# A change to a kernel

A Trainium2 kernel in raw Bass. Each change is traced through the code before it is run; then its result is given, and at the end why.

## The inputs

The reference program's inputs, by name, type and shape:

~~~text
L0_attn_h: float32 [2, 2048, 256]
L0_attn_gamma: float32 [256]
L0_attn_beta: float32 [256]
L0_attn_Wq: float32 [256, 1024]
L0_attn_bq: float32 [1024]
L0_attn_Wk: float32 [256, 1024]
L0_attn_bk: float32 [1024]
L0_attn_Wv: float32 [256, 1024]
L0_attn_bv: float32 [1024]
L0_attn_Wo: float32 [1024, 256]
L0_attn_bo: float32 [256]
L0_ffn_w_gate: int32 [768, 256]
L0_ffn_w_up: int32 [768, 256]
L0_ffn_w_down: int32 [256, 768]
~~~

## The kernel

This version passes the check below. Parts that the changes do not touch are left out, as marked.

~~~python
from contextlib import ExitStack
import concourse.bass as bass
from concourse import mybir
ALU = mybir.AluOpType
ACT = mybir.ActivationFunctionType
AX = mybir.AxisListType
F32 = mybir.dt.float32
F32R = mybir.dt.float32r
BF16 = mybir.dt.bfloat16
I32 = mybir.dt.int32
P = 128
BATCH, SEQ, DM = 2, 2048, 256
HEADS, DK = 16, 64
HID = 768
PAIRS = HEADS // 2
TT = SEQ // P
KC = DM // P
MC = HID // P
QKV = 3 * P
TG = 4
GROUPS = TT // TG
OC = HEADS * DK // P
SCALE = DK ** -0.5
DEQ = 1.0 / 127.0
EPS = 1e-5
MASKED = -1e30
ROWS = 2 * TT
COUPLES = ROWS // 2
def postln_block_kernel(nc, h, gamma, beta, wqkv, bqkv, wo, bo, wgate_t, wup_t, wdown_t,
                        cos, sin, ident, ident2, mask, attn, out):
    with ExitStack() as ctx:
        def sb(name, shape, dt):
            return ctx.enter_context(nc.sbuf_tensor(name, shape, dt))
        def sem(name):
            return ctx.enter_context(nc.semaphore(name))
# ... lines 36 to 53 left out
        with ExitStack() as ctx_attn:
            def sba(name, shape, dt):
                return ctx_attn.enter_context(nc.sbuf_tensor(name, shape, dt))
# ... lines 57 to 75 left out
        def split_sb(name, n):
            t = sb(name, [P, 2, n], F32R)
            return [t[:, 0, :], t[:, 1, :]]
# ... lines 79 to 97 left out
        with ExitStack() as ctx_ps:
            s_ps = ctx_ps.enter_context(nc.psum_tensor("s_ps", [P, 4, 512], F32))
            t_ps = ctx_ps.enter_context(nc.psum_tensor("t_ps", [P, 3, 512], F32))
            o_ps = ctx_ps.enter_context(nc.psum_tensor("o_ps", [P, 512], F32))
        s_bank = [s_ps[:, i, :] for i in range(4)]
        gu_ps = ctx.enter_context(nc.psum_tensor("gu_ps", [P, 4, 512], F32))
        y_ps = ctx.enter_context(nc.psum_tensor("y_ps", [P, TG * DM], F32))[:, :]
        z_ps = ctx.enter_context(nc.psum_tensor("z_ps", [P, TG * DM], F32))[:, :]
# ... lines 106 to 118 left out
        a_hi = sem("a_hi")
        a_lo = sem("a_lo")
        w_in = sem("w_in")
        w_hi = sem("w_hi")
        w_lo = sem("w_lo")
        qkv_done = sem("qkv_done")
        qkv_copied = sem("qkv_copied")
        v_hi = sem("v_hi")
        v_lo = sem("v_lo")
        biased = sem("biased")
        rope_mul = sem("rope_mul")
        roped = sem("roped")
        b_scaled = sem("b_scaled")
        b_in = [sem(f"b_in{i}") for i in range(2)]
        qk_turned = sem("qk_turned")
        qk_hi_done = sem("qk_hi_done")
        qk_lo_done = sem("qk_lo_done")
        scored = sem("scored")
        max_part = sem("max_part")
# ... lines 138 to 142 left out
        pv_done = sem("pv_done")
        o_out = sem("o_out")
        o_turned = sem("o_turned")
        r_sum = sem("r_sum")
# ... lines 147 to 171 left out
        x_lo = sem("x_lo")
        gate_up = sem("gate_up")
        silu_done = sem("silu_done")
        hid_done = sem("hid_done")
        hid_hi = sem("hid_hi")
        hid_lo = sem("hid_lo")
        z_done = sem("z_done")
        tile_done = sem("tile_done")
        out_stored = sem("out_stored")
        MUL, TURN_QK, EXP, TURN, PV, FIN = 4, 2, -1, -2, -4, -6
        order = [(0, t) for t in range(TT)] + [(1, t) for t in range(TT)]
        def row(j):
            return order[j % ROWS]
        def row_units(j):
            return [(j, u) for u in range(row(j)[1] // 4 + 1)]
        def width(x):
            return min(4, row(x[0])[1] + 1 - 4 * x[1])
        NU = sum(len(row_units(j)) for j in range(ROWS))
        assert NU % 4 == 0
        def units_to(j):
            return NU * (j // ROWS) + sum(len(row_units(a)) for a in range(j % ROWS + 1))
        def unit_no(x):
            return units_to(x[0] - 1) + x[1]
        NPART = sum(len(row_units(j)) for j in range(ROWS) if len(row_units(j)) > 1)
        def parts_to(j):
            return NPART * (j // ROWS) + sum(len(row_units(a)) for a in range(j % ROWS + 1)
                                             if len(row_units(a)) > 1)
        class Steps:
            def __init__(self, kind):
                self.rows = range(0 if kind == "first" else -ROWS, ROWS if kind == "last" else 2 * ROWS)
                self.steps = range(-MUL if kind == "first" else 0, ROWS - FIN if kind == "last" else ROWS)
            def tile(self, i, stage):
                return [i + stage] if i + stage in self.rows else []
            def units(self, i, stage):
                return row_units(i + stage) if i + stage in self.rows else []
            def couple(self, i, stage):
                return [(i + stage) // 2] if i + stage in self.rows else []
            def final(self, i):
                return self.couple(i, FIN) if i % 2 == 0 else []
        WEIGHTS_A, WEIGHTS_B, BIAS_A, BIAS_B = TT - 2, 2 * TT - 4, TT + 4, 4
        FIRST, MIDDLE, LAST = Steps("first"), Steps("middle"), Steps("last")
        ring = []
        for i in range(ROWS):
            tr = [("turn",) + x for x in MIDDLE.units(i, TURN)]
            ring += tr[0:1] + [("out", 2 * c, 0) for c in MIDDLE.final(i)] + [("mul", i + MUL, 0)]
            ring += tr[1:2] + [("qk", i + TURN_QK, 0)] + tr[2:4]
        while len(ring) % 3:
            ring.append(None)
        slots = {x: n for n, x in enumerate(ring) if x}
        ring_step = {"turn": -TURN, "out": -FIN, "mul": -MUL, "qk": -TURN_QK}
        def slot(x):
            kind, j, u = x
            pairs = (j + ring_step[kind]) // ROWS
            return slots[(kind, j - pairs * ROWS, u)] + pairs * len(ring)
        def bank(kind, j, u=0):
            return t_ps[:, slot((kind, j, u)) % 3, :]
        def use_before(seq, x):
            n = slot(x) - 3
            while True:
                pairs, y = n // len(ring), ring[n % len(ring)]
                if y is not None:
                    y = (y[0], y[1] + pairs * ROWS, y[2])
                    if y[1] in seq.rows:
                        return y
                    if y[1] + ring_step[y[0]] < seq.steps[0]:
                        return None
                n -= 3
        block = ctx.enter_context(nc.Block())
        @block.sync
        def _(sp):
            for dst, src in ((cos_sb[:, :, :], cos), (sin_sb[:, :, :], sin), (id_f[:, :], ident),
                             (id_2[:, :], ident2), (id_b[:, :], mask[0]), (mask_b[:, :], mask[1]),
                             (gam[:, :], gamma),
                             (bet[:, :], beta)):
                sp.dma_start(dst, src).then_inc(const_in, 16)
            sp.wait_ge(primed, 1)
            with sp.Fori(0, BATCH) as b:
# ... lines 249 to 251 left out
                def load_w(cols):
                    for j in range(3):
                        sp.dma_start(w_raw[:, :, j, :],
                                     wqkv[j, :, bass.ds(cols, P)].rearrange("(k p) n -> p k n", p=P))\
                          .then_inc(w_in, 16)
                def load_b(head, cols):
                    here = slice(head * DK, (head + 1) * DK)
                    for j in range(3):
                        sp.dma_start(b_qkv[:, j, here],
                                     bqkv[j, bass.ds(cols, DK)].partition_broadcast(P)).then_inc(b_in[head], 16)
                load_w(0)
                load_b(0, 0)
                load_b(1, DK)
                def pair(pr, last):
                    it = b * PAIRS + pr
                    split = sp.snap(it * 4 + 4)
                    biases_used = [sp.snap(it * ROWS + TT), sp.snap(it * ROWS + 2 * TT)]
                    divided = [sp.snap(it * COUPLES + COUPLES // 2), sp.snap(it * COUPLES + COUPLES)]
                    cols = [sp.snap(pr * P), sp.snap(pr * P + DK)]
                    next_cols = [sp.snap(pr * P + P), sp.snap(pr * P + (P + DK))]
                    all_stored = sp.snap(b * (16 * PAIRS) + (16 * PAIRS + 16))
                    all_projected = sp.snap(it * ROWS + ROWS)
                    if not last:
                        sp.wait_ge(w_lo, split)
                        load_w(next_cols[0])
                    for head in range(2):
                        if not last:
                            sp.wait_ge(biased, biases_used[head])
                            load_b(head, next_cols[head])
                        elif head == 1:
                            sp.wait_ge(qkv_done, all_projected)
                            for dst, src, k in ((wo_raw, wo, OC), (wg_raw, wgate_t, KC), (wu_raw, wup_t, KC),
                                                (wd_raw, wdown_t, MC)):
                                if dst is wd_raw:
                                    sp.wait_ge(o_stored[0], all_stored)
                                sp.dma_start(dst.rearrange("p (k n) -> p k n", k=k),
                                             src.rearrange("(k p) n -> p k n", p=P)).then_inc(cw_in, 16)
                        sp.wait_ge(normed, divided[head])
                        sp.dma_start(attn[bass.ds(b, 1), :, bass.ds(cols[head], DK)]
# ... lines 291 to 297 left out
                sp.dma_start(bo_sb[:, :], bo.partition_broadcast(P)).then_inc(bo_in, 16)
                def load_o(rows):
                    sp.dma_start(o_all, attn[bass.ds(b, 1), bass.ds(rows, TG * P), :]
                                 .rearrange("a (t p) n -> p (a t) n", p=P)).then_inc(o_in, 16)
                def load_h(rows):
                    sp.dma_start(h_g.rearrange("p (t d) -> p t d", t=TG),
                                 h[bass.ds(b, 1), bass.ds(rows, TG * P), :]
                                 .rearrange("a (t p) d -> p (a t) d", p=P)).then_inc(hg_in, 16)
                def store_out(rows):
                    sp.dma_start(out[bass.ds(b, 1), bass.ds(rows, TG * P), :]
                                 .rearrange("a (t p) d -> p (a t) d", p=P),
                                 out_g.rearrange("p (t d) -> p t d", t=TG)).then_inc(out_stored, 16)
                load_o(0)
                load_h(0)
                with sp.Fori(0, GROUPS - 1) as g:
                    c = b * GROUPS + g
                    turned_o, added, done = sp.snap(c * OC + OC), sp.snap(c + 1), sp.snap(c + 2)
                    rows, next_rows = sp.snap(g * (TG * P)), sp.snap(g * (TG * P) + TG * P)
                    sp.wait_ge(c_turned, turned_o)
                    load_o(next_rows)
                    sp.wait_ge(x_added, added)
                    load_h(next_rows)
                    sp.wait_ge(tile_done, done)
                    store_out(rows)
                last_done = sp.snap(b * GROUPS + GROUPS + 1)
                sp.wait_ge(tile_done, last_done)
                store_out((GROUPS - 1) * TG * P)
            sp.wait_ge(out_stored, 16 * BATCH * GROUPS + 16)
            for head in range(2):
                sp.wait_ge(o_stored[head], 16 * BATCH * PAIRS + 16)
        @block.gpsimd
        def _(pool):
            pool.wait_ge(const_in, 16 * 8)
            def tile(n, head, t):
                x = qkv_f[t % 4]
                here = slice(head * DK, (head + 1) * DK)
                pool.wait_ge(qkv_copied, n + 1)
                nc.gpsimd.tensor_tensor(x[:, :, :], x[:, :, :], b_qkv[:, :, here], ALU.add).then_inc(biased, 1)
                pool.wait_ge(biased, n + 1)
                pool.wait_ge(roped, 2 * n + 8)
                x4 = x[:, 0:2, :].rearrange("p v (a d) -> p (v a) d", a=2)
                nc.gpsimd.tensor_tensor(rope_s[:, :, :].rearrange("p v (a d) -> p (v a) d", a=2), x4,
                                        sin_sb[:, t, :].unsqueeze(1).broadcast_to([P, 4, DK // 2]),
                                        ALU.mult).then_inc(rope_mul, 1)
                pool.wait_ge(rope_mul, 2 * n + 1)
                nc.gpsimd.tensor_tensor(x4, x4, cos_sb[:, t, :].unsqueeze(1).broadcast_to([P, 4, DK // 2]),
                                        ALU.mult).then_inc(rope_mul, 1)
                pool.wait_ge(rope_mul, 2 * n + 2)
                pool.wait_ge(qk_turned, n + 1)
                half = DK // 2
                for a, op in ((0, ALU.subtract), (1, ALU.add)):
                    c = x[:, 0:2, a * half:(a + 1) * half].unsqueeze(2).broadcast_to([P, 2, 2, half])
                    s = rope_s[:, :, (1 - a) * half:(2 - a) * half].unsqueeze(2).broadcast_to([P, 2, 2, half])
                    nc.gpsimd.tensor_tensor(rope_d[t % 2][:, :, :, a * half:(a + 1) * half], c, s, op)\
                      .then_inc(roped, 1)
                pool.wait_ge(v_hi, n + 1)
                nc.gpsimd.tensor_tensor(v_st[:, t, head, 1, :], x[:, 2, :], v_st[:, t, head, 0, :].bitcast(F32),
                                        ALU.subtract).then_inc(v_lo, 1)
            with pool.Fori(0, BATCH * PAIRS) as it:
                for j in range(ROWS):
                    head, t = row(j)
                    if t == 0:
                        pool.wait_ge(b_scaled, it * 2 + (head + 1))
                    tile(it * ROWS + j, head, t)
        @block.scalar
        def _(act):
            act.wait_ge(const_in, 16 * 8)
            act.wait_ge(primed, 1)
            with act.Fori(0, BATCH) as b:
                act.wait_ge(out_stored, b * (16 * GROUPS) + 16)
                act.wait_ge(a_eps, b + 1)
                nc.scalar.activation(std[:, :], mv[:, :, 1], ACT.Sqrt).then_inc(a_std, 1)
                for i in range(KC * GROUPS):
# ... lines 371 to 376 left out
                    act.wait_ge(a_affine, b * 8 + (i + 1))
                    nc.scalar.activation(hn[:, 0, k, 512 * g:512 * (g + 1)], hn_f[i % 2], ACT.Copy)\
                      .then_inc(a_hi, 1)
                def weights(n, head):
                    act.wait_ge(w_in, n * 48 + 48)
                    wh = w_hl[:, 0, :, :].rearrange("p k (j n) -> p k j n", j=3)
                    here = slice(head * DK, (head + 1) * DK)
                    nc.scalar.activation(wh[:, :, 0, here], w_raw[:, :, 0, here], ACT.Copy, scale=SCALE)\
                      .then_inc(w_hi, 1)
                    nc.scalar.activation(wh[:, :, 1:3, here], w_raw[:, :, 1:3, here], ACT.Copy).then_inc(w_hi, 1)
                def bias(n, head):
                    act.wait_ge(b_in[head], n * 48 + 48)
                    here = slice(head * DK, (head + 1) * DK)
                    nc.scalar.activation(b_qkv[:, 0, here], b_qkv[:, 0, here], ACT.Copy, scale=SCALE)\
                      .then_inc(b_scaled, 1)
                def run(seq, it):
                    def copy_qkv(j):
                        n = it * ROWS + j
                        act.wait_ge(qkv_done, n + 1)
                        act.wait_ge(v_lo, n + 1)
                        act.wait_ge(roped, n * 2 + 2)
                        nc.scalar.activation(qkv_f[j % 4][:, :, :], bank("mul", j)[:, 0:3 * DK]
                                             .rearrange("p (j d) -> p j d", j=3), ACT.Copy).then_inc(qkv_copied, 1)
                    def copy_v(j):
                        head, t = row(j)
                        act.wait_ge(biased, it * ROWS + (j + 1))
                        nc.scalar.activation(v_st[:, t, head, 0, :], qkv_f[j % 4][:, 2, :], ACT.Copy).then_inc(v_hi, 1)
                    def qk_hi_part(j):
                        head, t = row(j)
                        act.wait_ge(qk_turned, it * ROWS + (j + 3))
                        nc.scalar.activation(qk_hi[:, head:4:2, t * P:(t + 1) * P],
                                             bank("qk", j)[:, 0:2 * P].rearrange("p (v n) -> p v n", v=2), ACT.Copy)\
                          .then_inc(qk_hi_done, 1)
                    def hi_part(x):
                        j, u = x
                        n, t = width(x), row(j)[1]
                        if j - 4 in seq.rows:
                            act.wait_ge(pv_done, it * COUPLES + (j // 2 - 1))
                        act.wait_ge(turned, it * NU + (unit_no(x) + 1))
                        nc.scalar.activation(
                            pt_hi[:, (j // 2) % 2, 4 * u:4 * u + n, (t % 2) * P:(t % 2 + 1) * P],
                            bank("turn", j, u)[:, 0:n * P].rearrange("p (k q) -> p k q", k=n), ACT.Copy)\
                          .then_inc(p_hi, 1)
                    def exp_part(x):
                        j, u = x
                        head, t = row(j)
                        w = width(x) * P
                        act.wait_ge(maxed, it * ROWS + (j + 1))
                        if j - 2 in seq.rows and u == 0:
                            act.wait_ge(turned, it * NU + units_to(j - 2))
                        nc.scalar.activation(probs[:, j % 2, 512 * u:512 * u + w],
                                             s_bank[unit_no(x) % 4][:, 0:w], ACT.Exp,
                                             bias=nmax[:, j % 2:j % 2 + 1],
                                             accum_out=rsum[:, head * TT + t, u:u + 1]).then_inc(exped, 1)
                    def copy_out(c):
                        act.wait_ge(pv_done, it * COUPLES + (c + 1))
                        if 2 * c - 2 in seq.rows:
                            act.wait_ge(o_turned, it * COUPLES + c)
                        nc.scalar.activation(o_sum[:, :], o_ps[:, 0:2 * P], ACT.Copy).then_inc(o_out, 1)
                    for i in seq.steps:
                        tr, ex = seq.units(i, TURN), seq.units(i, EXP)
                        for k in range(4):
                            for x in tr[k:k + 1]:
                                hi_part(x)
                            for x in ex[k:k + 1]:
                                exp_part(x)
                            if k == 0:
                                for j in seq.tile(i, MUL - 1):
                                    copy_v(j)
                                for j in seq.tile(i, MUL):
                                    copy_qkv(j)
                            if k == 1:
                                for j in seq.tile(i, TURN_QK):
                                    qk_hi_part(j)
                        if i % 2 == 1:
                            for c in seq.couple(i, PV):
                                copy_out(c)
                        if i == BIAS_B:
                            bias(it, 1)
                        if seq is not LAST:
                            if i == WEIGHTS_A:
                                act.wait_ge(qkv_done, it * ROWS + TT)
                                weights(it + 1, 0)
                            if i == WEIGHTS_B:
                                act.wait_ge(qkv_done, it * ROWS + 2 * TT)
                                weights(it + 1, 1)
                            if i == BIAS_A:
# ... lines 464 to 468 left out
                with act.Fori(1, PAIRS - 1) as pr:
                    run(MIDDLE, b * PAIRS + pr)
                run(LAST, b * PAIRS + (PAIRS - 1))
                act.wait_ge(cw_in, b * 64 + 64)
                for dst, raw in ((wo_hl, wo_raw), (wg_hl, wg_raw), (wu_hl, wu_raw), (wd_hl, wd_raw)):
                    nc.scalar.activation(dst[0], raw, ACT.Copy).then_inc(cw_hi, 1)
                def attn_hi(c):
                    for k in range(OC):
                        act.wait_ge(c_turned, c * OC + (k + 1))
                        nc.scalar.activation(o_t[0][:, 512 * k:512 * (k + 1)], gu_bank[k % 4], ACT.Copy)\
                          .then_inc(c_hi, 1)
                def root(n):
                    act.wait_ge(ln_eps, n + 1)
                    nc.scalar.activation(std[:, 0:TG], mv[:, 0:TG, 1], ACT.Sqrt).then_inc(ln_std, 1)
                def ffn_hi(c):
                    act.wait_ge(ln_rows, c * TG + TG)
                    nc.scalar.activation(x1_keep, x1_g, ACT.Copy).then_inc(x_kept, 1)
                    for k in range(KC):
                        act.wait_ge(x_turned, c * KC + (k + 1))
# ... lines 488 to 511 left out
        def _(dve):
            nc.vector.memset(rsum[:, :, :], 0.0).then_inc(ones_ready, 1)
            nc.vector.memset(rstd[:, 0:1], 0.0).then_inc(qk_turned, 2)
            nc.vector.memset(rstd[:, 1:2], 0.0).then_inc(v_lo, 4)
            nc.vector.memset(rstd[:, 2:3], 0.0).then_inc(roped, 8)
            nc.vector.memset(nmax[:, 1:2], 0.0).then_inc(tile_done, 1)
            nc.vector.memset(rinv[:, :], 0.0).then_inc(out_stored, 16)
# ... lines 519 to 522 left out
            with dve.Fori(0, BATCH) as b:
# ... lines 524 to 530 left out
                dve.wait_ge(a_aggr, b * (TT + 1) + (TT + 1))
                nc.vector.tensor_scalar(mv[:, :, 1], mv[:, :, 1], EPS, None, ALU.add).then_inc(a_eps, 1)
                dve.wait_ge(a_std, b + 1)
                nc.vector.reciprocal(rstd[:, :], std[:, :]).then_inc(a_rstd, 1)
# ... lines 535 to 544 left out
                def weights(n, head):
                    dve.wait_ge(w_in, n * 48 + 48)
                    dve.wait_ge(w_hi, n * 4 + (2 * head + 2))
                    wv = w_hl[:, :, :, :].rearrange("p a k (j n) -> p a k j n", j=3)
                    here = slice(head * DK, (head + 1) * DK)
                    nc.vector.scalar_tensor_tensor(
                        wv[:, 1, :, 0, here], w_raw[:, :, 0, here], SCALE, wv[:, 0, :, 0, here].bitcast(F32),
                        ALU.mult, ALU.subtract).then_inc(w_lo, 1)
                    nc.vector.tensor_tensor(
                        wv[:, 1, :, 1:3, here], w_raw[:, :, 1:3, here], wv[:, 0, :, 1:3, here].bitcast(F32),
                        ALU.subtract).then_inc(w_lo, 1)
                def run(seq, it):
                    def qk_lo_part(j):
                        head, t = row(j)
                        here = slice(t * P, (t + 1) * P)
                        src = bank("qk", j)
                        dve.wait_ge(qk_hi_done, it * ROWS + (j + 1))
                        nc.vector.tensor_tensor(k_lo[:, head, here], src[:, P:2 * P],
                                                qk_hi[:, 2 + head, here].bitcast(F32), ALU.subtract)\
                          .then_inc(qk_lo_done, 1)
                        nc.vector.tensor_tensor(qk_hi[DK:P, head, here], src[DK:P, 0:P],
                                                qk_hi[DK:P, head, here].bitcast(F32), ALU.subtract)\
                          .then_inc(qk_lo_done, 1)
                    def unit_max(x):
                        j, u = x
                        n = len(row_units(j))
                        if j - 2 in seq.rows and u == 0:
                            dve.wait_ge(exped, it * NU + units_to(j - 2))
                        dve.wait_ge(scored, it * NU + (unit_no(x) + 1))
                        scores = s_bank[unit_no(x) % 4][:, 0:width(x) * P]
                        if n == 1:
                            nc.vector.tensor_reduce(nmax[:, j % 2:j % 2 + 1], scores, AX.X, ALU.max, negate=True)\
                              .then_inc(maxed, 1)
                            return
                        nc.vector.tensor_reduce(nmax_part[:, j % 2, u:u + 1], scores, AX.X, ALU.max, negate=True)\
                          .then_inc(max_part, 1)
                        if u == n - 1:
                            dve.wait_ge(max_part, it * NPART + parts_to(j))
                            nc.vector.tensor_reduce(nmax[:, j % 2:j % 2 + 1], nmax_part[:, j % 2, 0:n],
                                                    AX.X, ALU.min).then_inc(maxed, 1)
                    def lo_part(x):
                        j, u = x
                        n, t = width(x), row(j)[1]
                        dve.wait_ge(p_hi, it * NU + (unit_no(x) + 1))
                        here = (slice(None), (j // 2) % 2, slice(4 * u, 4 * u + n),
                                slice((t % 2) * P, (t % 2 + 1) * P))
                        nc.vector.tensor_tensor(
                            pt_lo[here], bank("turn", j, u)[:, 0:n * P].rearrange("p (k q) -> p k q", k=n),
                            pt_hi[here].bitcast(F32), ALU.subtract).then_inc(p_lo, 1)
                    def invert(c):
                        head, t = row(2 * c)
                        rows = slice(head * TT + t, head * TT + t + 2)
                        nc.vector.tensor_reduce(rtot[:, rows], rsum[:, rows, :], AX.X, ALU.add).then_inc(r_sum, 1)
                        dve.wait_ge(r_sum, it * COUPLES + (c + 1))
                        nc.vector.reciprocal(rinv[:, rows], rtot[:, rows]).then_inc(r_inv, 1)
                    def divide(c):
                        head, t = row(2 * c)
                        rows = slice(head * TT + t, head * TT + t + 2)
                        if t == 0:
                            dve.wait_ge(o_stored[head], it * 16 + 16)
                        dve.wait_ge(o_turned, it * COUPLES + (c + 1))
                        dve.wait_ge(r_inv, it * COUPLES + (c + 1))
                        nc.vector.tensor_tensor(
                            o_norm[:, t:t + 2, head * DK:(head + 1) * DK],
                            bank("out", 2 * c)[:, 0:2 * DK].rearrange("p (a d) -> p a d", a=2),
                            rinv[:, rows].unsqueeze(2).broadcast_to([P, 2, DK]), ALU.mult).then_inc(normed, 1)
                    for i in seq.steps:
                        tr, sc = seq.units(i, TURN), seq.units(i, 0)
                        for k in range(4):
                            for x in tr[k:k + 1]:
                                lo_part(x)
                            for x in sc[k:k + 1]:
                                unit_max(x)
                            if k == 0:
                                for c in seq.final(i):
                                    divide(c)
                            if k == 1:
                                for j in seq.tile(i, TURN_QK):
                                    qk_lo_part(j)
                        if i % 2 == 0:
                            for c in seq.couple(i, PV):
                                invert(c)
                        if seq is not LAST:
                            if i == WEIGHTS_A:
# ... lines 629 to 634 left out
                with dve.Fori(1, PAIRS - 1) as pr:
                    run(MIDDLE, b * PAIRS + pr)
                run(LAST, b * PAIRS + (PAIRS - 1))
                for n, (dst, raw) in enumerate(((wo_hl, wo_raw), (wg_hl, wg_raw), (wu_hl, wu_raw),
# ... lines 639 to 641 left out
                def attn_lo(c):
                    for k in range(OC):
                        dve.wait_ge(c_hi, c * OC + (k + 1))
                        nc.vector.tensor_tensor(o_t[1][:, 512 * k:512 * (k + 1)], gu_bank[k % 4],
                                                o_t[0][:, 512 * k:512 * (k + 1)].bitcast(F32), ALU.subtract)\
                          .then_inc(c_lo, 1)
                def norm(x, n, rows_done):
# ... lines 649 to 654 left out
                    dve.wait_ge(ln_stats, n * (2 * TG + 1) + (2 * TG + 1))
                    nc.vector.tensor_scalar(mv[:, 0:TG, 1], mv[:, 0:TG, 1], EPS, None, ALU.add).then_inc(ln_eps, 1)
                    dve.wait_ge(ln_std, n + 1)
                    nc.vector.reciprocal(rstd[:, 0:TG], std[:, 0:TG]).then_inc(ln_rstd, 1)
# ... lines 659 to 663 left out
                def first_norm(c, n, first):
                    dve.wait_ge(hg_in, c * 16 + 16)
                    dve.wait_ge(y_done, c + 1)
                    if not first:
                        dve.wait_ge(x_kept, c)
                        dve.wait_ge(x_turned, c * KC)
                    nc.vector.scalar_tensor_tensor(x1_g, h_g, 2.0, y_ps, ALU.mult, ALU.add).then_inc(x_added, 1)
                    dve.wait_ge(x_added, c + 1)
                    if first:
                        dve.wait_ge(bo_in, c * 4 + 16)
                    x3 = x1_g.rearrange("p (t d) -> p t d", t=TG)
                    nc.vector.tensor_tensor(x3, x3, bo_sb[:, :].unsqueeze(1).broadcast_to([P, TG, DM]),
                                            ALU.add).then_inc(x_biased, 1)
                    dve.wait_ge(x_biased, c + 1)
                    norm(x1_g, n, ln_rows)
# ... lines 679 to 697 left out
                def second_norm(c, n):
                    dve.wait_ge(z_done, c + 1)
                    dve.wait_ge(x_kept, c + 1)
                    dve.wait_ge(out_stored, c * 16 + 16)
                    nc.vector.scalar_tensor_tensor(out_g, z_ps, DEQ, x1_keep, ALU.mult, ALU.add)\
                      .then_inc(z_added, 1)
                    dve.wait_ge(z_added, c + 2)
                    norm(out_g, n, out_rows)
                    dve.wait_ge(out_rows, c * TG + TG)
                    nc.vector.memset(pause[:, :], 0.0).then_inc(tile_done, 1)
# ... lines 708 to 718 left out
        def _(pe):
            def product(dst, lhs, rhs, first=True, last=True):
                nc.tensor.matmul(dst, lhs[0], rhs[0], start=first, stop=False)
                nc.tensor.matmul(dst, lhs[1], rhs[0], start=False, stop=False)
                return nc.tensor.matmul(dst, lhs[0], rhs[1], start=False, stop=last)
# ... lines 724 to 726 left out
            with pe.Fori(0, BATCH) as b:
# ... lines 728 to 737 left out
                def run(seq, it):
                    def ring_free(kind, j, u=0):
                        y = use_before(seq, (kind, j, u))
                        if y is None:
                            return
                        kind, j, u = y
                        if kind == "turn":
                            pe.wait_ge(p_lo, it * NU + (unit_no((j, u)) + 1))
                        elif kind == "out":
                            pe.wait_ge(normed, it * COUPLES + (j // 2 + 1))
                        elif kind == "mul":
                            pe.wait_ge(qkv_copied, it * ROWS + (j + 1))
                        else:
                            pe.wait_ge(qk_lo_done, it * (2 * ROWS) + (2 * j + 2))
                    def multiply(j):
                        head, t = row(j)
                        ring_free("mul", j)
                        if t == 0:
                            pe.wait_ge(w_lo, it * 4 + (4 * (j // ROWS) + 2 * head + 2))
                        here = slice(t * P, (t + 1) * P)
                        for k in range(KC):
                            last = product(bank("mul", j)[:, 0:3 * DK], [hn[:, a, k, here] for a in range(2)],
                                           [w_hl[:, a, k, :].rearrange("p (j h d) -> p j h d", j=3, h=2)[:, :, head, :]
                                            for a in range(2)], first=(k == 0), last=(k == KC - 1))
                        last.then_inc(qkv_done, 1)
                    def turn_qk(j):
                        ring_free("qk", j)
                        pe.wait_ge(roped, it * (2 * ROWS) + (2 * j + 10))
                        for v in range(2):
                            last = nc.tensor.transpose(bank("qk", j)[:, v * P:(v + 1) * P],
                                                       rope_d[j % 2][:, v, :, :].rearrange("p a d -> p (a d)"),
                                                       id_f[:, :])
                        last.then_inc(qk_turned, 1)
                    def scores(x):
                        j, u = x
                        head, t = row(j)
                        q = qk_hi[:, head, t * P:(t + 1) * P]
                        n = unit_no(x)
# ... lines 776 to 780 left out
                        if n >= 4 or seq is not FIRST:
                            pe.wait_ge(exped, it * NU + (n - 3))
                        nc.tensor.matmul(dst, q, qk_hi[:, 2 + head, k0:k0 + w], start=True, stop=False)
                        last = nc.tensor.matmul(dst, q, k_lo[:, head, k0:k0 + w], start=False, stop=not diag)
                        if diag:
                            last = nc.tensor.matmul(dst[:, w - P:w], id_b[:, :], mask_b[:, :],
                                                    start=False, stop=True)
                        last.then_inc(scored, 1)
                    def turn_probs(x):
                        j, u = x
                        ring_free("turn", j, u)
                        pe.wait_ge(exped, it * NU + (unit_no(x) + 1))
                        for k in range(width(x)):
                            last = nc.tensor.transpose(bank("turn", j, u)[:, k * P:(k + 1) * P],
                                                       probs[:, j % 2, (4 * u + k) * P:(4 * u + k + 1) * P],
                                                       id_f[:, :])
                        last.then_inc(turned, 1)
                    def pv_part(c, half, part):
                        head, t0 = row(2 * c)
                        n = t0 + 2
                        e = 4 * half + part
                        if e == 0:
                            pe.wait_ge(p_lo, it * NU + units_to(2 * c + 1))
                            pe.wait_ge(v_lo, it * ROWS + (2 * c + 6))
                            if 2 * c - 2 in seq.rows:
                                pe.wait_ge(o_out, it * COUPLES + c)
                        for k in range(e * n // 8, (e + 1) * n // 8):
                            c0 = P if k == n - 1 else 0
                            v = v_st[:, k, head, :, :].rearrange("p a d -> p (a d)")
                            for src in (pt_hi, pt_lo):
                                last = nc.tensor.matmul(o_ps[:, c0:2 * P], v, src[:, c % 2, k, c0:2 * P],
                                                        start=(k == 0 and src is pt_hi),
                                                        stop=(k == n - 1 and src is pt_lo),
                                                        skip_group_check=True)
                        if e == 7:
                            last.then_inc(pv_done, 1)
                    def turn_out(c):
                        ring_free("out", 2 * c)
                        pe.wait_ge(o_out, it * COUPLES + (c + 1))
                        for a in range(2):
                            last = nc.tensor.matmul(bank("out", 2 * c)[:, a * DK:(a + 1) * DK],
                                                    o_sum[:, a * P:(a + 1) * P], id_2[:, :],
                                                    start=True, stop=True)
                        last.then_inc(o_turned, 1)
                    if seq is FIRST:
                        pe.wait_ge(a_lo, b * 8 + 8)
                    for i in seq.steps:
                        tr, sc = seq.units(i, TURN), seq.units(i, 0)
                        for k in range(4):
                            for x in tr[k:k + 1]:
                                turn_probs(x)
                            if k == 0:
                                for c in seq.final(i):
                                    turn_out(c)
                            for c in seq.couple(i, PV):
                                pv_part(c, i % 2, k)
                            if k == 0:
                                for j in seq.tile(i, MUL):
                                    multiply(j)
                            if k == 1:
                                for j in seq.tile(i, TURN_QK):
                                    turn_qk(j)
                            for x in sc[k:k + 1]:
                                scores(x)
                run(FIRST, b * PAIRS)
                with pe.Fori(1, PAIRS - 1) as pr:
                    run(MIDDLE, b * PAIRS + pr)
                run(LAST, b * PAIRS + (PAIRS - 1))
                def project_out(c):
                    for t in range(TG):
                        for k in range(OC):
                            last = product(y_ps[:, t * DM:(t + 1) * DM],
                                           [x[:, 512 * k + t * P:512 * k + (t + 1) * P] for x in o_t],
                                           [x[:, k * DM:(k + 1) * DM] for x in wo_hl],
                                           first=(k == 0), last=(k == OC - 1))
                    last.then_inc(y_done, 1)
                def turn_attn(c):
                    pe.wait_ge(o_in, c * 16 + 16)
                    for k in range(OC):
                        if k >= 4:
                            pe.wait_ge(c_lo, c * OC + (k - 3))
                        for t in range(TG):
                            last = nc.tensor.transpose(gu_bank[k % 4][:, t * P:(t + 1) * P],
                                                       o_all[:, t, k * P:(k + 1) * P], id_f[:, :])
                        last.then_inc(c_turned, 1)
# ... lines 866 to 884 left out
                def ffn_down(c):
                    pe.wait_ge(hid_lo, c * MC + MC)
                    pe.wait_ge(z_added, c + 1)
                    for t in range(TG):
                        for m in range(MC):
                            last = product(z_ps[:, t * DM:(t + 1) * DM],
                                           [x[:, 512 * m + t * P:512 * m + (t + 1) * P] for x in hid_t],
                                           [x[:, m * DM:(m + 1) * DM] for x in wd_hl],
                                           first=(m == 0), last=(m == MC - 1))
                    last.then_inc(z_done, 1)
# ... lines 895 to 906 left out
_INS = ["h", "gamma", "beta", "wqkv", "bqkv", "wo", "bo", "wgate_t", "wup_t", "wdown_t",
        "cos", "sin", "ident", "ident2", "mask"]
def kernel(L0_attn_h, L0_attn_gamma, L0_attn_beta, L0_attn_Wq, L0_attn_bq, L0_attn_Wk, L0_attn_bk,
# ... lines 910 to 932 left out
    args = [nc.dram_tensor(f"in_{n}", arrays[n].shape, mybir.dt.from_np(arrays[n].dtype),
                           kind="ExternalInput").ap() for n in _INS]
    attn = nc.dram_tensor("attn", (BATCH, SEQ, HEADS * DK), F32, kind="Internal").ap()
    out = nc.dram_tensor("out", (BATCH, SEQ, DM), F32, kind="ExternalOutput").ap()
# ... lines 937 to 940 left out
~~~

## The check

Each version is built for the chip and then run in the instruction-level simulator with its race detector on. The run must end, and the outputs must be finite and agree with the reference within bounds. A version can fail by a data race, a semaphore race, a deadlock, NaN or inf, wrong values, a read of memory that it has not written, or a refusal by the build. The simulator fills memory that was never written with NaN and refuses most reads of bytes that still belong to an earlier tile. The race detector takes semaphore waits and drains, with what follows from them, as order. Queue order serves between TensorE's matmuls and transposes, except in the row-tile case below; on another engine it does not order a compute instruction's write after an earlier compute instruction's read, whatever the distance. It also counts as data races, when nothing orders them, two engines on one PSUM bank and 32-partition quadrant, reads included; two matmuls from different row tiles of one tiling mode into one bank and quadrant; and two Pool instructions in which different Q7 cores both read or both write the same 16 partitions, the cores being counted from each operand's start partition. A wait on an engine's compute instruction covers its earlier compute instructions. Most reads of SBUF or PSUM bytes last written under another tensor's name are refused, padding included.

## Change 1, to the kernel above

~~~diff
--- before.py
+++ after.py
@@ -125,7 +125,6 @@
         qkv_copied = sem("qkv_copied")
         v_hi = sem("v_hi")
         v_lo = sem("v_lo")
-        biased = sem("biased")
         rope_mul = sem("rope_mul")
         roped = sem("roped")
         b_scaled = sem("b_scaled")
@@ -178,7 +177,7 @@
         z_done = sem("z_done")
         tile_done = sem("tile_done")
         out_stored = sem("out_stored")
-        MUL, TURN_QK, EXP, TURN, PV, FIN = 4, 2, -1, -2, -4, -6
+        MUL, TURN_QK, EXP, TURN, PV, FIN = 5, 2, -1, -2, -4, -6
         order = [(0, t) for t in range(TT)] + [(1, t) for t in range(TT)]
         def row(j):
             return order[j % ROWS]
@@ -213,8 +212,8 @@
         ring = []
         for i in range(ROWS):
             tr = [("turn",) + x for x in MIDDLE.units(i, TURN)]
-            ring += tr[0:1] + [("out", 2 * c, 0) for c in MIDDLE.final(i)] + [("mul", i + MUL, 0)]
-            ring += tr[1:2] + [("qk", i + TURN_QK, 0)] + tr[2:4]
+            ring += tr[0:1] + [("mul", i + MUL, 0)] + tr[1:2] + [("qk", i + TURN_QK, 0)]
+            ring += tr[2:3] + [("out", 2 * c, 0) for c in MIDDLE.final(i)] + tr[3:4]
         while len(ring) % 3:
             ring.append(None)
         slots = {x: n for n, x in enumerate(ring) if x}
@@ -276,7 +275,7 @@
                         load_w(next_cols[0])
                     for head in range(2):
                         if not last:
-                            sp.wait_ge(biased, biases_used[head])
+                            sp.wait_ge(qkv_copied, biases_used[head])
                             load_b(head, next_cols[head])
                         elif head == 1:
                             sp.wait_ge(qkv_done, all_projected)
@@ -330,10 +329,7 @@
             pool.wait_ge(const_in, 16 * 8)
             def tile(n, head, t):
                 x = qkv_f[t % 4]
-                here = slice(head * DK, (head + 1) * DK)
                 pool.wait_ge(qkv_copied, n + 1)
-                nc.gpsimd.tensor_tensor(x[:, :, :], x[:, :, :], b_qkv[:, :, here], ALU.add).then_inc(biased, 1)
-                pool.wait_ge(biased, n + 1)
                 pool.wait_ge(roped, 2 * n + 8)
                 x4 = x[:, 0:2, :].rearrange("p v (a d) -> p (v a) d", a=2)
                 nc.gpsimd.tensor_tensor(rope_s[:, :, :].rearrange("p v (a d) -> p (v a) d", a=2), x4,
@@ -356,8 +352,6 @@
             with pool.Fori(0, BATCH * PAIRS) as it:
                 for j in range(ROWS):
                     head, t = row(j)
-                    if t == 0:
-                        pool.wait_ge(b_scaled, it * 2 + (head + 1))
                     tile(it * ROWS + j, head, t)
         @block.scalar
         def _(act):
@@ -390,16 +384,9 @@
                     nc.scalar.activation(b_qkv[:, 0, here], b_qkv[:, 0, here], ACT.Copy, scale=SCALE)\
                       .then_inc(b_scaled, 1)
                 def run(seq, it):
-                    def copy_qkv(j):
-                        n = it * ROWS + j
-                        act.wait_ge(qkv_done, n + 1)
-                        act.wait_ge(v_lo, n + 1)
-                        act.wait_ge(roped, n * 2 + 2)
-                        nc.scalar.activation(qkv_f[j % 4][:, :, :], bank("mul", j)[:, 0:3 * DK]
-                                             .rearrange("p (j d) -> p j d", j=3), ACT.Copy).then_inc(qkv_copied, 1)
                     def copy_v(j):
                         head, t = row(j)
-                        act.wait_ge(biased, it * ROWS + (j + 1))
+                        act.wait_ge(qkv_copied, it * ROWS + (j + 1))
                         nc.scalar.activation(v_st[:, t, head, 0, :], qkv_f[j % 4][:, 2, :], ACT.Copy).then_inc(v_hi, 1)
                     def qk_hi_part(j):
                         head, t = row(j)
@@ -443,8 +430,6 @@
                             if k == 0:
                                 for j in seq.tile(i, MUL - 1):
                                     copy_v(j)
-                                for j in seq.tile(i, MUL):
-                                    copy_qkv(j)
                             if k == 1:
                                 for j in seq.tile(i, TURN_QK):
                                     qk_hi_part(j)
@@ -565,6 +550,17 @@
                         nc.vector.tensor_tensor(qk_hi[DK:P, head, here], src[DK:P, 0:P],
                                                 qk_hi[DK:P, head, here].bitcast(F32), ALU.subtract)\
                           .then_inc(qk_lo_done, 1)
+                    def copy_qkv(j):
+                        head, t = row(j)
+                        n = it * ROWS + j
+                        if t == 0:
+                            dve.wait_ge(b_scaled, it * 2 + (2 * (j // ROWS) + head + 1))
+                        dve.wait_ge(qkv_done, n + 1)
+                        dve.wait_ge(v_lo, n + 1)
+                        dve.wait_ge(roped, n * 2 + 2)
+                        nc.vector.tensor_tensor(
+                            qkv_f[j % 4][:, :, :], bank("mul", j)[:, 0:3 * DK].rearrange("p (j d) -> p j d", j=3),
+                            b_qkv[:, :, head * DK:(head + 1) * DK], ALU.add).then_inc(qkv_copied, 1)
                     def unit_max(x):
                         j, u = x
                         n = len(row_units(j))
@@ -616,6 +612,9 @@
                             for x in sc[k:k + 1]:
                                 unit_max(x)
                             if k == 0:
+                                for j in seq.tile(i, MUL):
+                                    copy_qkv(j)
+                            if k == 2:
                                 for c in seq.final(i):
                                     divide(c)
                             if k == 1:
@@ -795,16 +794,15 @@
                                                        probs[:, j % 2, (4 * u + k) * P:(4 * u + k + 1) * P],
                                                        id_f[:, :])
                         last.then_inc(turned, 1)
-                    def pv_part(c, half, part):
+                    def pv_part(c, part):
                         head, t0 = row(2 * c)
                         n = t0 + 2
-                        e = 4 * half + part
-                        if e == 0:
+                        if part == 0:
                             pe.wait_ge(p_lo, it * NU + units_to(2 * c + 1))
                             pe.wait_ge(v_lo, it * ROWS + (2 * c + 6))
                             if 2 * c - 2 in seq.rows:
                                 pe.wait_ge(o_out, it * COUPLES + c)
-                        for k in range(e * n // 8, (e + 1) * n // 8):
+                        for k in range(part * n // 6, (part + 1) * n // 6):
                             c0 = P if k == n - 1 else 0
                             v = v_st[:, k, head, :, :].rearrange("p a d -> p (a d)")
                             for src in (pt_hi, pt_lo):
@@ -812,7 +810,7 @@
                                                         start=(k == 0 and src is pt_hi),
                                                         stop=(k == n - 1 and src is pt_lo),
                                                         skip_group_check=True)
-                        if e == 7:
+                        if part == 5:
                             last.then_inc(pv_done, 1)
                     def turn_out(c):
                         ring_free("out", 2 * c)
@@ -822,6 +820,7 @@
                                                     o_sum[:, a * P:(a + 1) * P], id_2[:, :],
                                                     start=True, stop=True)
                         last.then_inc(o_turned, 1)
+                    PV_PARTS = [(0, 1), (0, 2), (0, 3), (1, 0), (1, 1), (1, 2)]
                     if seq is FIRST:
                         pe.wait_ge(a_lo, b * 8 + 8)
                     for i in seq.steps:
@@ -829,11 +828,12 @@
                         for k in range(4):
                             for x in tr[k:k + 1]:
                                 turn_probs(x)
-                            if k == 0:
+                            if k == 2:
                                 for c in seq.final(i):
                                     turn_out(c)
                             for c in seq.couple(i, PV):
-                                pv_part(c, i % 2, k)
+                                if (i % 2, k) in PV_PARTS:
+                                    pv_part(c, PV_PARTS.index((i % 2, k)))
                             if k == 0:
                                 for j in seq.tile(i, MUL):
                                     multiply(j)
~~~

### Trace

1. Hunks in order.
 - `biased` semaphore deleted.
 - `MUL` 4 → 5, so multiply, copy_qkv and copy_v each move one step earlier.
 - `ring`: "out" moves from after tr[0] to after tr[2] (t_ps banks).
 - SP `load_b` waits `qkv_copied` instead of `biased`.
 - Pool `tile`: in-place bias add, `biased` wait and `b_scaled` wait removed (qkv_f, b_qkv).
 - ACT: copy_qkv removed with its waits on qkv_done, v_lo, roped; copy_v waits `qkv_copied`.
 - DVE: new copy_qkv adds bank "mul" and b_qkv into qkv_f; called at k == 0; divide moves to k == 2.
 - PE: pv_part takes six parts; turn_out moves to k == 2.

2. `biased`: every printed use is removed. The omitted lines are said to be untouched, so a use there cannot be assumed.

3. Ring against PE issue order. PE at step i: k=0 turn tr0, multiply(i+5); k=1 tr1, turn_qk(i+2); k=2 tr2, turn_out; k=3 tr3. Ring: tr0, mul, tr1, qk, tr2, out, tr3. These agree, also with fewer units, because empty slices drop out. `ring_step` takes -MUL = -5, so FIRST's mul j=0 is step -5, pairs=-1, key ("mul",32), present from i=27. `len(ring) % 3 == 0` keeps banks fixed across pairs, and FIRST's steps start at -MUL = -5.

4. Does each bank wait name the last reader? "mul" waits `qkv_copied` for j+1, now raised by the DVE read itself. "out" waits `normed`, "turn" `p_lo`, "qk" the second `qk_lo_done`. One PSUM bank therefore never has PE and DVE together. The bank conflict suspicion closes on `pe.wait_ge(qkv_copied, it * ROWS + (j + 1))`, with DVE's `qkv_done` wait in the other direction.

5. The new operation: PSUM [P,3,64], SBUF b_qkv [P,3,64], output SBUF [P,3,64]. It has one PSUM input on VectorE, which the Trainium skill's PSUM page permits (two would not work). All operands span the same partitions.

6. qkv_f reuse. Tile n reuses tile n-4's buffer, and t%4 equals j%4 since TT=16. `v_lo` is primed with 4; after tile n-4 it reads 4+(n-3)=n+1, the value awaited. `roped` is primed with 8; 8+2(n-3)=2n+2, as awaited. Tile 0: 1 ≤ 4 and 2 ≤ 8 pass; tile 4: 5 and 10 need tile 0. The ACT read in copy_v precedes v_lo through Pool's `v_hi` wait. Pool reads x only after `qkv_copied` n+1 and writes columns 0:2 in place, while copy_v reads column 2. No unordered pair remains.

7. Bias. Does DVE see a scaled bias? Within pair `it`, head 0 of it gives count 2it+1, head 1 2it+2, and the next head 0 2it+3. The wait gives j=0: 2it+1; j=16: 2it+2; j=32: 2it+3. Bias(it,1) is issued on ACT at step 4, copy_qkv(16) is at step 11. BIAS_A is 20, copy_qkv(32) at step 27. The call for BIAS_A and the first call before run(FIRST) are left out; the old Pool wait on the same counts needed them too, and the old copy_v on ACT could not get past tile 0 without the first, so it precedes run.
 Raw columns 1:3 follow from ACT's `b_in` wait. Overwrite: SP waits qkv_copied it*32+16 for head 0, +32 for head 1, exactly the last reads. On batch 1, SP reaches `load_b(0, 0)` after waiting for the last `normed`, which follows every DVE copy on that engine; a wait on an engine's compute instruction covers its earlier compute instructions.

8. Does removal of ACT's waits expose something? copy_v overwrites v_st, earlier read by Pool: `qkv_copied` n came after DVE waited v_lo n+1, so Pool's tile n-32 is complete. PE's PV reads of v_st: next-pair head 0 starts copy_v(32) at step 28; ACT's copy_out(7) at step 19 waited for the last head-0 `pv_done`. For head 1, couple 15 ends at next-pair step 3 and copy_v(16) runs at step 12. Covered.

9. Batch 1 start: qkv_f may share bytes with second-phase buffers, and its writer is now DVE rather than ACT. ACT waits `out_stored` b*64+16 before its bias; DVE's tile 0 waits `b_scaled` 17, so it inherits that order. Pool follows through qkv_copied. PE's first multiply follows `a_lo`. This closes on `if t == 0: dve.wait_ge(b_scaled, ...)`.

10. pv_part. n=2: bounds 0,0,0,1,1,1,2, so k=0 in part 2 and k=1 in part 5. n=16: bounds 0,2,5,8,10,13,16. Part 5 is never empty, so `last` exists and start/stop fall once each. The six parts are taken in order at even k=1..3 and odd k=0..2; part 0 always carries the `p_lo`, `v_lo` and `o_out` waits. `pv_done` for couple c comes at step 2c+5, k=2; copy_out(c) at the end of step 2c+5; turn_out(c) at 2c+6; hi_part reusing pt_hi at 2c+6 (j=2c+4). LAST ends at step 37, couple 15's divide at 36.

11. Could the moves form a cycle? DVE step i: lo tr0, max sc0, copy_qkv(i+5), then k=1, then divide at k=2. PE has issued multiply(i+5) before scores sc0. copy_qkv(i+5) needs Pool tile i+1, which needs copy_v(i+1) at ACT step i-3 and turn_qk(i-1) at step i-3: older. copy_v(i+4) in ACT step i needs DVE step i-1.
 With four units: tr2 waits mul (DVE k=0), out waits tr1 (DVE k=1), tr3 waits qk (k=1), the next mul waits out (DVE k=2 of the previous step). With two: out waits mul. With one: out waits tr0, the next tr0 waits mul. The divide waits turn_out, which PE issues before scores at k=2, while DVE's max sc2 precedes divide; PE needs neither reply to reach those scores. `r_inv` comes from invert at step 2c+4. Every edge points to earlier work.

12. Weight timing under MUL=5. Tile 15 is multiplied at step 10, weights A at 14, tile 32 at 27. Tile 31 is at step 26, weights B at 28, next head 1 at step 11. ACT waits on qkv_done TT and 2*TT explicitly, so overwriting w_hl stays ordered. FIRST's initial weights and the body of `scores` are partly left out.

13. SP progress: next-pair bias loads wait for copies at steps 10 and 26; head 0's store waits for normed at step 20, head 1's for step 36, which is step 4 of the following pair. Bias(it,1) at step 4 needs a load issued before that last wait. No cycle.

14. Weighing: no fault followed from any step. The riskiest new access is DVE's write of qkv_f and read of b_qkv, closed by the `v_lo`/`roped` counts and the tile-0 `b_scaled` wait. The forecast is that the version passes; what remains is the left-out setup lines.

Verdict before the run: it passes the check (chance of passing: 90 in 100).

### Result

The version passed the check.

## Why change 1 passed

A near version failed with a data race:

~~~text
PsumBankConflict: PSUM bank conflict (core 0): PE WRITE(o_ps) and the earlier Activation READ(o_ps) both use PSUM bank 7, partitions 0-31, and nothing orders them: the earlier instruction is Activation instruction #52 and engine PE is only synchronized with Activation instructions through #51.
Prior Instruction I-1144 : ACT Activation wait:S[pv_done]>=R[Activation_tmp_1141] out=[dt.float32@o_sum_set:[[256, 128], [1, 256]]] in=[dt.float32@o_ps_set:[[512, 128], [1, 256]], 0, 1, 0] func=ActivationFunctionType.Copy  update:S[o_out]++1
[cut]
~~~

From that version to this one (the hunks that bear on the fault; 2 others are left out):

~~~diff
--- before.py
+++ after.py
@@ -225,6 +225,4 @@
         def bank(kind, j, u=0):
             return t_ps[:, slot((kind, j, u)) % 3, :]
-        def o_half(c):
-            return o_ps[:, (c % 2) * 2 * P:(c % 2 + 1) * 2 * P]
         def use_before(seq, x):
             n = slot(x) - 3
@@ -422,5 +420,5 @@
                         if 2 * c - 2 in seq.rows:
                             act.wait_ge(o_turned, it * COUPLES + c)
-                        nc.scalar.activation(o_sum[:, :], o_half(c), ACT.Copy).then_inc(o_out, 1)
+                        nc.scalar.activation(o_sum[:, :], o_ps[:, 0:2 * P], ACT.Copy).then_inc(o_out, 1)
                     for i in seq.steps:
                         tr, ex = seq.units(i, TURN), seq.units(i, EXP)
@@ -797,22 +795,21 @@
                                                        id_f[:, :])
                         last.then_inc(turned, 1)
-                    def pv_part(c, half, part):
+                    def pv_part(c, part):
                         head, t0 = row(2 * c)
                         n = t0 + 2
-                        e = 4 * half + part
-                        if e == 0:
+                        if part == 0:
                             pe.wait_ge(p_lo, it * NU + units_to(2 * c + 1))
                             pe.wait_ge(v_lo, it * ROWS + (2 * c + 6))
-                            if 2 * c - 4 in seq.rows:
-                                pe.wait_ge(o_out, it * COUPLES + (c - 1))
-                        for k in range(e * n // 8, (e + 1) * n // 8):
+                            if 2 * c - 2 in seq.rows:
+                                pe.wait_ge(o_out, it * COUPLES + c)
+                        for k in range(part * n // 6, (part + 1) * n // 6):
                             c0 = P if k == n - 1 else 0
                             v = v_st[:, k, head, :, :].rearrange("p a d -> p (a d)")
                             for src in (pt_hi, pt_lo):
-                                last = nc.tensor.matmul(o_half(c)[:, c0:2 * P], v, src[:, c % 2, k, c0:2 * P],
+                                last = nc.tensor.matmul(o_ps[:, c0:2 * P], v, src[:, c % 2, k, c0:2 * P],
                                                         start=(k == 0 and src is pt_hi),
                                                         stop=(k == n - 1 and src is pt_lo),
                                                         skip_group_check=True)
-                        if e == 7:
+                        if part == 5:
                             last.then_inc(pv_done, 1)
                     def turn_out(c):
~~~

The place most likely to break is `o_ps`: 512 fp32 columns are one 2 KiB bank, written by PE in `pv_part` and read by ACT in `copy_out`. Couple c starts at step 2c+4, k=1, just after ACT's `copy_out` for c-1, issued at the end of step 2c+3. The change also moves `turn_out(c-1)`, which waits on the same `o_out` count, to k=2, so it no longer comes ahead of the first part. What keeps the bank safe is `pe.wait_ge(o_out, it * COUPLES + c)` under `if part == 0:`; that count means copy c-1 has finished.

The near version put alternate couples in column halves through `o_half(c)` and waited only for `it * COUPLES + (c - 1)`, the copy two couples back. Both halves lie in one bank, and its first two parts precede `turn_out(c-1)` if its loop, which is not printed, has `turn_out` at k=2 as here. Its message is PE WRITE against Activation READ on `o_ps`, bank 7, PE knowing ACT through #51 but not #52. The couples are not named; likely they are consecutive.

The deciding rule is in the message and the Trainium skill's PSUM page: two engines on one bank and quadrant conflict even at disjoint columns. The passing run settles nothing about the chip.

The trace in hindsight. The forecast was right. Step 10 decided it, by placing `copy_out` at step 2c+5 and naming the `o_out` wait, but it never asked whether PE and ACT share the `o_ps` bank; step 4's bank check covers only `t_ps`. Step 10 is false in "part 0 always carries the `p_lo`, `v_lo` and `o_out` waits": under `if 2 * c - 2 in seq.rows`, couple 0 of FIRST tests -2 against rows starting at 0 and has no `o_out` wait. Steps 2, 7 and 12 leaned on left-out lines: other uses of `biased`, the first bias and BIAS_A calls, and the initial weights. The pass settles these for the simulator.

To carry over. When matmul parts move against the copy that empties their accumulator, count the wait before the first part by PSUM bank, not by columns, and check whether another wait that used to come earlier has moved behind it.
